# A change to a kernel

A Trainium2 kernel in raw Bass. Each change is traced through the code before it is run; then its result is given, and at the end why.

## The inputs

From the reference program:

~~~python
kernel_name = 'mk_macaron_d1_jaxref_r8_22ae50'
~~~

The reference program's inputs, by name, type and shape:

~~~text
L0_attn_x: float32 [2, 1024, 128]
L0_attn_W_kv_down: float32 [128, 128]
L0_attn_W_k_up: float32 [128, 128]
L0_attn_W_v_up: float32 [128, 128]
L0_attn_W_q: float32 [128, 128]
L0_attn_W_q_rope: float32 [128, 32]
L0_attn_W_k_rope: float32 [128, 32]
L0_attn_W_o: float32 [128, 128]
L0_ffn_Wqkv: float32 [6, 128, 3072]
L0_ffn_q_scale: float32 [6, 64]
L0_ffn_k_scale: float32 [6, 64]
L0_ffn_Wo: float32 [6, 1024, 128]
L0_ffn_ln_g: float32 [6, 128]
L0_ffn_ln_b: float32 [6, 128]
L0_ffn_W1: float32 [6, 128, 682]
L0_ffn_b1: float32 [6, 682]
L0_ffn_W2: float32 [6, 341, 128]
L0_ffn_b2: float32 [6, 128]
~~~

## The kernel

This version passes the check below. Parts that the changes do not touch are left out, as marked.

~~~python
import concourse.bass as bass
from concourse import mybir
from contextlib import ExitStack
import numpy as np
B, T, D = 2, 1024, 128
P = 128
NT = T // P
DEPTH, HEADS, DH, WIN = 6, 16, 64, 32
INNER = HEADS * DH
PAIRS = HEADS // 2
NW = P // WIN
F = int(D * 4 * 2 / 3)
FP = [min(P, F - P * j) for j in range(-(-F // P))]
NF = len(FP)
UNITS = B * NT
CHUNK = 512
CHUNKS = B * T // CHUNK
QK_SCALE = 8.0
MA_H, MA_D, MA_R = 16, 8, 32
MA_SCALE = float(MA_D + MA_R) ** -0.5
NEG = -3.0e38
CREDIT = 4
def macaron_program(nc, x_in, wqkv_in, wo_in, w1_in, w2_in, vec_in, scale_in, ma_down_in, ma_heads_in,
# ... lines 24 to 27 left out
    with ctx:
        def sb(name, shape, dt=fp32):
            return ctx.enter_context(nc.sbuf_tensor(name, shape, dt))
        def sem(name):
            return ctx.enter_context(nc.semaphore(name))
# ... lines 33 to 44 left out
        def bank(b, n=1):
            return psum[:, 512 * b:512 * (b + n)]
        w_const, w_attn, w_out, w_ffn = sem("w_const"), sem("w_attn"), sem("w_out"), sem("w_ffn")
        kept = [sem("kept0"), sem("kept1")]
        xs_ready, qk_ready, v_ready = sem("xs_ready"), sem("qk_ready"), sem("v_ready")
        lo_ready, w_hi, w_split = sem("lo_ready"), sem("w_hi"), sem("w_split")
# ... lines 51 to 58 stand in the diff
        diag_ready, rb_ready, xn_ready = sem("diag_ready"), sem("rb_ready"), sem("xn_ready")
        w1_ready, gel_ready, hid_ready = sem("w1_ready"), sem("gel_ready"), sem("hid_ready")
        w2_ready, x_ready, var_step, aff_step = sem("w2_ready"), sem("x_ready"), sem("var_step"), sem("aff_step")
        set_up, ln_step, ln_ready, ln_T = sem("set_up"), sem("ln_step"), sem("ln_ready"), sem("ln_T")
        flat_ready, flat_T = sem("flat_ready"), sem("flat_T")
        stored = sem("stored")
        w_rot, w_global, k_ones = sem("w_rot"), sem("w_global"), sem("k_ones")
        c_made, c_kept, turn_made, turn_mul = sem("c_made"), sem("c_kept"), sem("turn_made"), sem("turn_mul")
        turn_sum, turn_hi, turn_split = sem("turn_sum"), sem("turn_hi"), sem("turn_split")
        turn_k_sent, turn_q_spread = sem("turn_k_sent"), sem("turn_q_spread")
        heads_made, heads_hi, heads_split = sem("heads_made"), sem("heads_hi"), sem("heads_split")
        heads_sent, gv_made, gv_kept = [sem("heads_sent0"), sem("heads_sent1")], sem("gv_made"), sem("gv_kept")
        s_made, top_kept, tops_turned, top_hi = sem("s_made"), sem("top_kept"), sem("tops_turned"), sem("top_hi")
        top_split, tops_sent = sem("top_split"), sem("tops_sent")
        st_made, gp_made, go_made, go_kept = sem("st_made"), sem("gp_made"), sem("go_made"), sem("go_kept")
        gpack_made, gover_made, gon_made = sem("gpack_made"), sem("gover_made"), sem("gon_made")
        gturn_made, gon_turned = sem("gturn_made"), sem("gon_turned")
        gout_made, gx_added, go_clear = sem("gout_made"), sem("gx_added"), sem("go_clear")
        passed_sp, passed_pool = sem("passed_sp"), sem("passed_pool")
# ... lines 78 to 90 stand in the diff
            return 4 if c else 1
        def spread_bank(c):
            return 4 if c else 2
        def down_bank(c):
            return 5 if c + 1 < CHUNKS else 7
        def kept_by(layer, i, n):
            return (layer * NT + 2 * i + n // 2 + 1) * 16
        def plain(eng):
            eng.sem_inc(passed_sp if eng is nc.sync else passed_pool, 1)
        def rsqrt(v, x, tmp, step, first, op0, c0, op1, c1, between=()):
            u, h, a, y = tmp
            n = [0]
            pieces = iter(between)
            def link(ins):
                ins.then_inc(step, 1)
                n[0] += 1
                piece = next(pieces, None)
                if piece:
                    piece()
                v.wait_ge(step, first + n[0])
            if op1 is None:
                link(v.tensor_scalar(h, x, c0, -0.5, op0, ALU.mult))
                link(v.tensor_scalar(y.bitcast(i32), h.bitcast(i32), -0.5,
                                     1597463007.0 - 2.0 ** 30 - 2.0 ** 22, ALU.mult, ALU.add))
            else:
                link(v.tensor_scalar(u, x, c0, c1, op0, op1))
                v.tensor_scalar(h, u, -0.5, None, ALU.mult)
                link(v.tensor_scalar(y.bitcast(i32), u.bitcast(i32), -0.5, 1597463007.0, ALU.mult, ALU.add))
            for _ in range(3):
                link(v.tensor_tensor(a, y, h, ALU.mult))
                link(v.tensor_tensor(a, a, y, ALU.mult))
                link(v.scalar_tensor_tensor(y, a, 1.5, y, ALU.add, ALU.mult))
        RSQRT = 11
        with nc.sbuf_tensor("mask_f", [P, NT * 2 * WIN], fp32) as mask_f, nc.Block() as block:
# ... lines 125 to 131 left out
            def _(v):
                for s in counted["vector"]:
                    v.sem_inc(s, CREDIT)
# ... lines 135 to 145 left out
            def _(a):
                for s in counted["scalar"]:
                    a.sem_inc(s, CREDIT)
            @block.tensor
            def _(pe):
                for s in counted["tensor"]:
                    pe.sem_inc(s, CREDIT)
            @block.gpsimd
            def _(g):
                for s in counted["gpsimd"]:
                    g.sem_inc(s, CREDIT)
                g.memset(Y[:], 0.0).then_inc(set_up, 1)
        ln_count = [0]
        def normalise(v, ln_x, ln_q):
# ... lines 160 to 173 left out
            v.tensor_tensor(ln_x, ln_x, ln_s[3][:].unsqueeze(2).broadcast_to(wide),
                            ALU.mult).then_inc(ln_ready, 1)
# ... lines 176 to 181 left out
        def window_half(half, scope):
            L0 = DEPTH * half
            def sb(name, shape, dt=fp32):
                return scope.enter_context(nc.sbuf_tensor(f"{name}{half}", shape, dt))
            X = sb("X", [P, B, T + 4])
# ... lines 187 to 191 left out
            def cut(*shape):
                n = int(np.prod(shape))
                v = pool[:, at[0]:at[0] + n]
                at[0] += n
                names = "abcd"[:len(shape)]
                if len(shape) > 1:
                    v = v.rearrange(f"p ({' '.join(names)}) -> p {' '.join(names)}",
                                    **dict(zip(names[1:], shape[1:])))
                return v
            wo = cut(PAIRS, D)
            w1 = cut(2 * F)
            w2 = cut(NF, D)
            vec = cut(2 * NF + 3)
            scales = cut(4 * DH)
            turn = cut(NT, 4, DH)
            xs = cut(2, P)
            wqkv = pool[:, at[0]:at[0] + 3 * INNER]
            sq = cut(2 * INNER)
            qn = cut(2, HEADS, DH)
# ... lines 211 to 217 stand in the diff
            v_last = [cut(INNER) for _ in range(2)]
            S = cut(HEADS, 2 * WIN)
            top, total, over = cut(HEADS), cut(HEADS), cut(HEADS)
            pT = cut(HEADS, P)
            pT_last = cut(HEADS, WIN)
            turned_P = cut(HEADS, 2 * WIN)
            oT = cut(PAIRS, P)
# ... lines 225 to 232 left out
            ln_x, ln_q = cut(B * NT, D), cut(B * NT, D)
            def load_projections(sp, l):
                sp.dma_start(wqkv, wqkv_in[bass.ds(l, 1)].rearrange("a p n -> p (a n)")).then_inc(w_attn, 16)
                sp.dma_start(scales, scale_in[bass.ds(l, 1)].rearrange("a p n -> p (a n)")).then_inc(w_attn, 16)
            def round_weights(copy, layer):
                copy(wqkv_hi[:], wqkv).then_inc(w_hi, 1)
            def rest_of_weights(g, layer):
                g.wait_ge(w_hi, done(layer))
# ... lines 241 to 248 stand in the diff
                                  ALU.mult).then_inc(turn_ready, 1)
                eng.wait_ge(turn_ready, done(layer))
            with nc.Block() as block:
                @block.gpsimd
                def _(g):
                    for t in kT + v_last + V + [pT, pT_last]:
# ... lines 255 to 262 left out
                def _(v):
# ... lines 264 to 267 left out
                    v.wait_ge(w_attn, (L0 + 1) * 32)
# ... lines 269 to 273 left out
                def _(a):
                    a.wait_ge(w_attn, (L0 + 1) * 32)
# ... lines 276 to 288 left out
            with nc.Block() as block:
                @block.sync
                def _(sp):
                    def layer(l):
                        U0, C0 = (l + L0) * UNITS, (l + L0) * CHUNKS
                        sp.wait_ge(wo_ready, done(U0 - 1))
                        plain(sp)
                        sp.dma_start(wo, wo_in[bass.ds(l, 1)].rearrange("a p c n -> p (a c) n")).then_inc(w_out, 16)
                        sp.wait_ge(x_ready, done(C0 - 1))
                        plain(sp)
# ... lines 299 to 306 stand in the diff
                                plain(sp)
# ... lines 308 to 320 stand in the diff
                @block.tensor
                def _(pe):
                    with pe.Fori(0, DEPTH) as l:
                        U0, C0 = (l + L0) * UNITS, (l + L0) * CHUNKS
                        def output(V0, k):
                            pe.wait_ge(o_out, done(V0 + k, 2, 1))
# ... lines 327 to 330 left out
                        def turned_scores(V0, i, k, v_behind, between=None, middle=None):
                            U = V0 + k
                            pe.wait_ge(rot_ready, done(U, 2, 0))
                            if isinstance(i, int) and i == 0 and k == 0:
                                pe.wait_ge(x_ready, done(C0 - 1))
                            for p in range(4):
                                if p == 1:
                                    pe.wait_ge(o_out, done(U - 2, 2, 1))
                                if p == 2:
                                    if middle:
                                        middle()
                                    pe.wait_ge(rot_ready, done(U, 2, 1))
                                if p >= 2:
                                    pe.wait_ge(t_out, done(U, 4, p - 2))
                                for j in range(4):
                                    c = 4 * (p % 2) + j
                                    last = pe.transpose(bank(7 - p % 2)[:, P * j:P * j + P],
                                                        rot[:, p // 2, 2 * c:2 * c + 2, :], ident)
                                last.then_inc(t_ready, 1)
                            if between:
# ... lines 351 to 357 stand in the diff
                            pe.wait_ge(k_kept, done(U))
                            for c in range(PAIRS):
                                if c % 4 == 0:
                                    pe.wait_ge(t_out, done(U, 4, 2 + c // 4))
                                for w in range(NW):
                                    o = bank(4 + c // 4)[WIN * w:WIN * w + WIN, P * (c % 4):P * (c % 4) + P]
                                    last = pe.matmul(o, qT[:, c, WIN * w:WIN * w + WIN],
                                                     kT[k % 2][:, c, :, WIN * w:WIN * w + 2 * WIN],
                                                     start=False, stop=(c % 4 == 3))
# ... lines 367 to 373 stand in the diff
                                r = 64 * (h % 2)
                                o = bank(6 + h // 8)[r:r + 64, P * (h // 2 % 4):P * (h // 2 % 4) + P]
                                pe.matmul(o, V[k % 4][:, DH * h:DH * h + DH], pT[:, h, :], start=True, stop=False)
                                last = pe.matmul(o[:, 0:WIN], v_last[k % 2][:, DH * h:DH * h + DH],
                                                 pT_last[:, h, :], start=False, stop=True)
                            last.then_inc(o_ready, 1)
                        def step(i, k, has):
                            U = U0 + 4 * i + k
                            def three_passes(o, c):
                                pe.matmul(o, xs_lo[:, k % 2, :], wqkv_hi[:, c], start=True, stop=False)
                                pe.matmul(o, xs_hi[:, k % 2, :], wqkv_lo[:, c], start=False, stop=False)
# ... lines 385 to 391 stand in the diff
                                    last = three_passes(bank(4 + j), slice(2 * INNER + 512 * j,
                                                                           2 * INNER + 512 * j + 512))
                                if 1 in parts:
                                    last.then_inc(v_ready, 1)
                            early = has(1) and not has(2)
                            if early:
                                v_products()
                            if has(0):
                                if k == 0:
                                    pe.wait_ge(w_split, done(l + L0))
                                pe.wait_ge(lo_ready, done(U))
                                for j in range(4):
                                    if j % 2 == 0:
                                        pe.wait_ge(qn_ready, done(U - 1, 2, j // 2))
# ... lines 406 to 412 left out
                            if has(3):
                                pe.wait_ge(o_out, done(U - 3, 2, 0))
                            def behind():
                                if k == 3:
                                    pe.wait_ge(w_out, (l + L0 + 1) * 16)
                                pe.wait_ge(t_out, done(U - 1, 4, 2))
# ... lines 419 to 423 left out
                        def mean(c):
                            pe.wait_ge(y_ready, done(U0 + 2 * (4 * (c // 2) + 3) + c % 2))
                            if c == 0:
                                pe.wait_ge(qn_ready, done(U0 + UNITS - 1, 2, 1))
                            else:
                                pe.wait_ge(hid_ready, done(C0 + c - 2, NF, 1))
                            pe.matmul(bank(mean_bank(c)), mean_w[:], Y[:, c % 2, CHUNK * (c // 2):CHUNK * (c // 2) + CHUNK],
                                      start=True, stop=True).then_inc(mu_ready, 1)
# ... lines 432 to 438 stand in the diff
                                last = pe.matmul(bank(var_bank(c))[:, j:j + 1], fsq[:, P * j:P * j + P], mean_w[:, 0:1],
                                                 start=True, stop=True)
                            last.then_inc(var_ready, 1)
                        def spread(c):
# ... lines 443 to 464 left out
                        W0 = U0 + 12
                        mean(0)
                        values(W0, 3, 1)
                        def behind():
                            variance(0)
                            pe.wait_ge(t_out, done(W0 + 3, 4, 2))
                            output(W0, 1)
                        pe.wait_ge(o_out, done(W0 + 1, 2, 0))
# ... lines 473 to 475 left out
                        pe.wait_ge(w_ffn, (l + L0 + 1) * 48)
# ... lines 477 to 495 left out
                def _(a):
                    with a.Fori(0, DEPTH) as l:
                        U0, C0 = (l + L0) * UNITS, (l + L0) * CHUNKS
                        def take(i, n):
# ... lines 500 to 506 left out
                            a.copy(xs_hi[:, n % 2, :], X[:, n % 2, bass.ds(t * P, P)]).then_inc(xs_ready, 1)
                        def turned(U, k, parts):
                            a.wait_ge(s_ready, done(U - 1))
                            for p in parts:
                                a.wait_ge(t_ready, done(U, 4, p))
                                if p < 2:
                                    a.copy(qT[:, 4 * p:4 * p + 4, :].rearrange("p c t -> p (c t)"),
                                           bank(7 - p)).then_inc(t_out, 1)
                                    continue
                                if p == 2:
                                    a.wait_ge(k_kept, done(U))
                                c = 4 * (p - 2)
                                for r in range(2):
                                    last = a.copy(kT[k % 2][64 * r:64 * r + 64, c:c + 4, r, WIN:WIN + P],
# ... lines 521 to 539 stand in the diff
                            for j in (1, 0):
                                a.copy(oT[:, 4 * j:4 * j + 4, :].rearrange("p c t -> p (c t)"),
                                       bank(6 + j)).then_inc(o_out, 1)
                        take(0, 0)
                        def step(i, k, has):
                            U = U0 + 4 * i + k
                            if has(0):
                                for q in range(2):
                                    a.wait_ge(qk_ready, done(U, 2, q))
                                    if q == 0:
                                        a.wait_ge(qn_ready, done(U - 1, 2, 0))
# ... lines 551 to 557 stand in the diff
                                products(U0 + 4 * i + k - 3)
                            if has(1):
                                turned(U0 + 4 * i + k - 1, k - 1, (0, 1, 2) if has(3) else ())
                            if has(0):
                                a.wait_ge(v_ready, done(U))
                                a.wait_ge(o_ready, done(U - 4))
                                if k >= 2:
                                    a.wait_ge(kept[k % 2], kept_by(l + L0, i, k - 2))
# ... lines 566 to 584 stand in the diff
                            if c + 1 < CHUNKS:
                                squares_of(c + 1)
                            for j in range(NF):
                                C = C0 + c
                                a.wait_ge(w1_ready, done(C, NF, j))
                                a.wait_ge(hid_ready, done(C, NF, j - 2))
# ... lines 591 to 598 stand in the diff
                def _(g):
                    def layer(l):
                        U0 = (l + L0) * UNITS
                        def rest(U, k):
                            g.wait_ge(xs_ready, done(U))
                            plain(g)
                            g.tensor_tensor(xs_lo[:, k % 2, :], xs[:, k % 2, :], xs_hi[:, k % 2, :],
                                            ALU.subtract).then_inc(lo_ready, 1)
                        def keep(U, k):
                            g.wait_ge(s_ready, done(U - 2))
                            b = kT[k % 2]
                            plain(g)
                            g.tensor_copy(b[:, :, :, 0:WIN], b[:, :, :, P:P + WIN]).then_inc(k_kept, 1)
                        def step(i, k, has):
                            U = U0 + 4 * i + k
                            if has(1):
                                keep(U - 1, k - 1)
                            if has(-1):
                                rest(U + 1, k + 1)
# ... lines 618 to 636 stand in the diff
                    with g.Fori(0, DEPTH - 1) as l:
                        layer(l)
                        g.wait_ge(v_ready, done((l + L0) * UNITS + UNITS - 1))
                        g.wait_ge(w_attn, (l + L0 + 2) * 32)
                        plain(g)
                        round_weights(g.tensor_copy, l + L0 + 1)
                        rest_of_weights(g, l + L0 + 1)
# ... lines 644 to 646 left out
                def _(v):
                    with v.Fori(0, DEPTH) as l:
                        U0, C0 = (l + L0) * UNITS, (l + L0) * CHUNKS
                        def probabilities(U):
                            def sums(part):
                                hs = slice(8 * part, 8 * part + 8)
                                if part == 0:
                                    v.wait_ge(p_ready, done(U))
                                v.tensor_reduce(total[:, hs], S[:, hs, :], AX.X, ALU.add).then_inc(soft_step, 1)
                            def over_sums():
                                v.wait_ge(soft_step, done(U, 5, 2))
                                v.reciprocal(over, total).then_inc(soft_step, 1)
                            def normal_part(part):
                                hs = slice(4 * part, 4 * part + 4)
                                if part == 0:
                                    v.wait_ge(soft_step, done(U, 5, 3))
                                ins = v.tensor_tensor(S[:, hs, :], S[:, hs, :], over[:, hs].unsqueeze(2)
                                                      .broadcast_to([P, 4, 2 * WIN]), ALU.mult)
                                if part == 3:
                                    ins.then_inc(soft_step, 1)
                            def turn_part(part):
# ... lines 668 to 674 stand in the diff
                            return ([lambda: sums(0), lambda: sums(1), over_sums]
                                    + [lambda part=part: normal_part(part) for part in range(4)]
                                    + [lambda part=part: turn_part(part) for part in range(4)])
                        def residual(U, i, k):
                            t, s = 2 * i + k // 2, k % 2
                            v.wait_ge(wo_ready, done(U))
                            v.tensor_tensor(Y[0:64, s, bass.ds(t * P, P)], bank(7)[0:64, 0:P],
# ... lines 682 to 699 stand in the diff
                                                           sq[:, INNER * q:INNER * (q + 1)].rearrange(
# ... lines 701 to 725 stand in the diff
                            v.tensor_tensor(xc, Y[:, c % 2, CHUNK * (c // 2):CHUNK * (c // 2) + CHUNK], bank(mean_bank(c)),
                                            ALU.subtract).then_inc(xc_ready, 1)
                        def deviation(c, between=()):
                            v.wait_ge(var_ready, done(C0 + c))
                            rsqrt(v, bank(var_bank(c))[:, 0:CHUNK // P], var, var_step, done(C0 + c, RSQRT, -1),
                                  ALU.mult, 1.0, ALU.add, 1e-5, between=between)
# ... lines 732 to 734 left out
                        def normal(c):
                            v.wait_ge(rb_ready, done(C0 + c))
                            v.tensor_tensor(xn, xc, bank(spread_bank(c)), ALU.mult).then_inc(aff_step, 1)
                            v.wait_ge(aff_step, done(C0 + c))
                            v.tensor_scalar(xn, xn, vec[:, 2 * NF:2 * NF + 1], vec[:, 2 * NF + 1:2 * NF + 2],
                                            ALU.mult, ALU.add).then_inc(xn_ready, 1)
                        def hidden(c, j):
                            m = FP[j]
                            v.wait_ge(gel_ready, done(C0 + c, NF, j))
                            v.wait_ge(w2_ready, done(C0 + c - 1))
                            v.scalar_tensor_tensor(hid[j][0:m, :], bank(2 * (j % 2))[0:m, :], vec[0:m, j:j + 1],
                                                   gel[j % 2][0:m, :], ALU.add, ALU.mult).then_inc(hid_ready, 1)
                        def result(c):
                            b, at0 = c % 2, CHUNK * (c // 2)
                            v.wait_ge(w2_ready, done(C0 + c))
                            for r in range(2):
                                rows = slice(64 * r, 64 * r + 64)
                                last = v.scalar_tensor_tensor(
                                    X[rows, b, at0 + r:at0 + r + CHUNK], bank(down_bank(c))[rows, :],
                                    vec[rows, 2 * NF + 2:2 * NF + 3], Y[rows, b, at0 + r:at0 + r + CHUNK],
                                    ALU.add, ALU.add)
                            last.then_inc(x_ready, 1)
                        W0 = U0 + 12
                        centre(0)
                        for piece in probabilities(W0 + 2):
                            piece()
# ... lines 761 to 767 stand in the diff
                        for c in range(CHUNKS):
                            more = c + 1 < CHUNKS
                            if more:
                                centre(c + 1)
                            hidden(c, 0)
                            if c < 2:
                                residual(W0 + 2 + c, 3, 2 + c)
# ... lines 775 to 781 left out
            with nc.Block() as block:
                @block.scalar
                def _(a):
                    for b in range(B):
                        a.copy(Y[0:64, b, 0:T], X[0:64, b, 0:T])
                        a.copy(Y[64:128, b, 0:T], X[64:128, b, 1:T + 1]).then_inc(flat_ready, 1)
# ... lines 788 to 801 left out
        def global_attention():
# ... lines 803 to 839 left out
            def make_keys(b, within):
# ... lines 841 to 850 left out
                def send(eng, s, q, rows):
                    n = 8 * b + 4 * s + q
                    eng.wait_ge(heads_split, H0 + CH * (4 * s + q + 1))
                    for i in rows:
                        eng.dma_start((k_st, q_st)[s][TR:TR + HR, 4 * q + i, :].bitcast(fp32),
                                      head_st[n % 2][WIN * i:WIN * i + HR, :].bitcast(fp32)).then_inc(heads_sent[n % 2], 16)
                with nc.Block() as block:
# ... lines 858 to 888 left out
                    def _(a):
                        for c in range(CH):
                            a.wait_ge(c_made, CH * b + c + 1)
                            a.copy(g_c[:, cols(c)], bank(c)).then_inc(c_kept, 1)
                        for s in range(2):
                            for q in range(4):
                                for d in range(CH):
# ... lines 896 to 899 left out
                                    a.copy(head_h[u % 2][:], bank(4 + u % 3)).then_inc(heads_hi, 1)
                                if q % 2 == 0:
# ... lines 902 to 905 left out
                                    a.copy(turn_h[:], turn_a[m % 2][:]).then_inc(turn_hi, 1)
# ... lines 907 to 913 left out
                    def _(v):
                        for s in range(2):
                            for q in range(4):
                                m = M0 + CH * s + q // 2
                                n = 8 * b + 4 * s + q
                                if q % 2 == 0:
# ... lines 920 to 923 left out
                                    v.tensor_tensor(turn_b[m % 2][:], bank(3)[0:TR, :], g_tab[:, 1, cols(q // 2)],
                                                    ALU.mult).then_inc(turn_mul, 1)
                                for d in range(CH):
# ... lines 927 to 930 left out
                                    v.scalar_tensor_tensor(head_st[n % 2][:, cols(d)], head_h[u % 2][:], g_lo[:, 2 + s:3 + s],
                                                           bank(4 + u % 3), ALU.mult, ALU.add).then_inc(heads_split, 1)
                                if q % 2 == 0:
# ... lines 934 to 938 left out
                                    v.scalar_tensor_tensor(turn_st[:, cols(q // 2)], turn_h[:], g_lo[0:TR, s:s + 1],
                                                           turn_a[m % 2][:], ALU.mult, ALU.add).then_inc(turn_split, 1)
# ... lines 941 to 963 left out
            SUPER = NT // 2
            UNIT = 2 * MA_H
            slots = [(s, quad, jp) for s in range(SUPER) for quad in range(4) for jp in range(s + 1)]
            NS = len(slots)
# ... lines 968 to 985 left out
            def attend(b, within):
# ... lines 987 to 994 left out
                U0, S0, E0, Q0, X0 = UNIT * SUPER * b, SUPER * b, 4 * NS * b, 4 * SUPER * b, NT * b
                with nc.Block() as block:
# ... lines 997 to 1110 left out
                    def _(a):
# ... lines 1112 to 1116 left out
                        def exponents(slot, i):
                            s, quad, jp = slots[slot]
                            e = E0 + 4 * slot + i
                            a.wait_ge(st_made, e + 1)
                            if NS * b + slot >= 2:
                                a.wait_ge(go_made, NS * b + slot - 1)
                            m = 2 * P * 2 if jp < s else 3 * P
                            a.activation(P_T[slot % 2][:, i].rearrange("p a b -> p (a b)")[:, 0:m], bank(4 + e % 2)[:, 0:m],
                                         ACT.Exp, scale=MA_SCALE).then_inc(gp_made, 1)
# ... lines 1126 to 1147 left out
                    def _(v):
# ... lines 1149 to 1174 left out
                        def add(s):
# ... lines 1176 to 1220 left out
def window_tables():
# ... lines 1222 to 1228 left out
    scale = (base[None, :] ** power[:, None]).astype(f)
    scale = np.concatenate([scale, scale], -1)
# ... lines 1231 to 1233 left out
    tab = np.stack([cos * s8, cos / scale, sin * s8, sin / scale], 1).astype(f)
# ... lines 1235 to 1246 left out
def global_rotary():
# ... lines 1248 to 1251 left out
    tab = np.stack([np.concatenate([cos, cos]), np.concatenate([-sin, sin])], 1).astype(f)
    return np.ascontiguousarray(np.concatenate([tab] * 3))
def low_rows():
    r = np.arange(P)
    turn, head = r // MA_R, r % WIN // MA_D
    return np.ascontiguousarray(-np.stack([turn == 2, turn == 1, head == 2, head == 1], 1).astype(np.float32))
def kernel(**inputs):
# ... lines 1259 to 1271 left out
    sc = np.concatenate([qs, ks, swap(qs), swap(ks)], -1)
    heads = lambda a: a.reshape(D, 4, 4, 1, MA_D)
# ... lines 1274 to 1297 left out
~~~

## The check

Each version is built for the chip and then run in the instruction-level simulator with its race detector on. The run must end, and the outputs must be finite and agree with the reference within bounds. A version can fail by a data race, a semaphore race, a deadlock, NaN or inf, wrong values, a read of memory that it has not written, or a refusal by the build. The simulator fills memory that was never written with NaN and refuses most reads of bytes that still belong to an earlier tile.

## Change 1, to the kernel above

~~~diff
--- before.py
+++ after.py
@@ -51,8 +51,8 @@
         sq_ready, qn_ready, cos_ready = sem("sq_ready"), sem("qn_ready"), sem("cos_ready")
         sin_ready, rot_ready, turn_ready = sem("sin_ready"), sem("rot_ready"), sem("turn_ready")
         t_ready, t_out, v_out = sem("t_ready"), sem("t_out"), sem("v_out")
-        k_kept, s_ready, s_taken, p_ready = sem("k_kept"), sem("s_ready"), sem("s_taken"), sem("p_ready")
-        block_ready, pt_ready = sem("block_ready"), sem("pt_ready")
+        k_kept, s_ready, top_ready, p_ready = sem("k_kept"), sem("s_ready"), sem("top_ready"), sem("p_ready")
+        block_ready, pt_sent = sem("block_ready"), sem("pt_sent")
         o_ready, o_out, wo_ready, y_ready = sem("o_ready"), sem("o_out"), sem("wo_ready"), sem("y_ready")
         norm_step, soft_step = sem("norm_step"), sem("soft_step")
         mu_ready, xc_ready, fsq_ready, var_ready = sem("mu_ready"), sem("xc_ready"), sem("fsq_ready"), sem("var_ready")
@@ -78,13 +78,15 @@
         counted = {
             "tensor": [qk_ready, v_ready, t_ready, s_ready, o_ready, wo_ready, mu_ready, var_ready,
                        rb_ready, w1_ready, w2_ready],
-            "scalar": [xs_ready, sq_ready, v_out, t_out, p_ready, pt_ready, o_out, fsq_ready, gel_ready],
-            "vector": [qn_ready, cos_ready, s_taken, block_ready, y_ready, norm_step, soft_step,
+            "scalar": [xs_ready, sq_ready, v_out, t_out, p_ready, pt_sent, o_out, fsq_ready, gel_ready],
+            "vector": [qn_ready, cos_ready, top_ready, block_ready, y_ready, norm_step, soft_step,
                        xc_ready, diag_ready, xn_ready, hid_ready, x_ready, var_step, aff_step],
             "gpsimd": [lo_ready, w_hi, w_split, sin_ready, rot_ready, turn_ready, k_kept],
         }
         def done(unit, per=1, part=0):
             return unit * per + part + 1 + CREDIT
+        def pt_by(unit):
+            return (unit + 1) * 16 * 2 * NW + CREDIT
         def mean_bank(c):
             return 3 if c else 0
         def var_bank(c):
@@ -211,7 +213,9 @@
             by_cos = cut(2, HEADS, DH)
             rot = cut(2, HEADS, DH)
             ss = cut(2 * HEADS)
-            nwt = [cut(2 * HEADS) for _ in range(4)]
+            nwt = [cut(2 * HEADS) for _ in range(3)]
+            norm = [cut(2 * HEADS) for _ in range(4)]
+            lift = [cut(HEADS) for _ in range(2)]
             qT = cut(PAIRS, P)
             kT = [cut(PAIRS, 2, WIN + P) for _ in range(2)]
             V = [cut(INNER) for _ in range(4)]
@@ -241,8 +245,8 @@
                 plain(g)
                 g.tensor_tensor(wqkv_lo[:], wqkv, wqkv_hi[:], ALU.subtract).then_inc(w_split, 1)
             def tables(eng, layer):
-                eng.wait_ge(cos_ready, done(layer * UNITS - 1, 2, 1))
-                eng.wait_ge(sin_ready, done(layer * UNITS - 1, 2, 1))
+                eng.wait_ge(cos_ready, done(layer * UNITS - 1))
+                eng.wait_ge(sin_ready, done(layer * UNITS - 1))
                 eng.tensor_tensor(turn.rearrange("p t a e -> p t (a e)"),
                                   rotary[:].rearrange("p t a e -> p t (a e)"),
                                   scales.unsqueeze(1).broadcast_to([P, NT, 4 * DH]),
@@ -299,8 +303,22 @@
                         sp.dma_start(w1, w1_in[bass.ds(l, 1)].rearrange("a p n -> p (a n)")).then_inc(w_ffn, 16)
                         sp.dma_start(w2, w2_in[bass.ds(l, 1)].rearrange("a p c n -> p (a c) n")).then_inc(w_ffn, 16)
                         sp.dma_start(vec, vec_in[bass.ds(l, 1)].rearrange("a p n -> p (a n)")).then_inc(w_ffn, 16)
+                        def diagonal(U):
+                            sp.wait_ge(block_ready, done(U))
+                            plain(sp)
+                            sp.wait_ge(o_ready, done(U - 1))
+                            plain(sp)
+                            sp.dma_start(pT_last[96:128, :, :], turned_P[0:WIN, :, 0:WIN]).then_inc(pt_sent, 16)
+                            for w in range(NW):
+                                rows = slice(WIN * w, WIN * w + WIN)
+                                if w:
+                                    sp.dma_start(pT[WIN * (w - 1):WIN * w, :, rows],
+                                                 turned_P[rows, :, 0:WIN]).then_inc(pt_sent, 16)
+                                sp.dma_start(pT[rows, :, rows], turned_P[rows, :, WIN:2 * WIN]).then_inc(pt_sent, 16)
                         def step(i, k, has):
                             U = U0 + 4 * i + k
+                            if has(2):
+                                diagonal(U - 2)
                             if has(0):
                                 sp.wait_ge(o_ready, done(U - 2))
                                 sp.wait_ge(v_out, done(U - 2))
@@ -308,13 +326,15 @@
                                 sp.dma_start(v_last[k % 2][96:128, :],
                                              V[(k - 2) % 4][96:128, :]).then_inc(kept[k % 2], 16)
                         attention(sp, step)
+                        diagonal(U0 + UNITS - 2)
+                        diagonal(U0 + UNITS - 1)
                     with sp.Fori(0, DEPTH - 1) as l:
                         layer(l)
                         last = (l + L0) * UNITS + UNITS - 1
                         sp.wait_ge(turn_ready, done(l + L0))
                         plain(sp)
-                        sp.wait_ge(sin_ready, done(last, 2, 1))
-                        sp.wait_ge(cos_ready, done(last, 2, 1))
+                        sp.wait_ge(sin_ready, done(last))
+                        sp.wait_ge(cos_ready, done(last))
                         plain(sp)
                         load_projections(sp, l + 1)
                     layer(DEPTH - 1)
@@ -351,7 +371,7 @@
                                 between()
                             pe.wait_ge(v_out, done(U + 1 if v_behind else U))
                             if not v_behind:
-                                pe.wait_ge(s_taken, done(U - 1))
+                                pe.wait_ge(p_ready, done(U - 1))
                             band = band_b[:, bass.ds(2 * i + k // 2, 1), :].broadcast_to([P, HEADS // 2, 2 * WIN])
                             for j in range(2):
                                 pe.matmul(bank(4 + j), ident_b[:], band, start=True, stop=False)
@@ -367,7 +387,7 @@
                             last.then_inc(s_ready, 1)
                         def values(V0, i, k):
                             U = V0 + k
-                            pe.wait_ge(pt_ready, done(U))
+                            pe.wait_ge(pt_sent, pt_by(U))
                             pe.wait_ge(y_ready, done(U - 1))
                             pe.wait_ge(kept[k % 2], kept_by(l + L0, i, k))
                             for h in range(HEADS):
@@ -385,7 +405,7 @@
                                 return pe.matmul(o, xs_hi[:, k % 2, :], wqkv_hi[:, c], start=False, stop=True)
                             def v_products(parts=range(2)):
                                 pe.wait_ge(lo_ready, done(U))
-                                pe.wait_ge(s_taken, done(U - 2))
+                                pe.wait_ge(p_ready, done(U - 2))
                                 if not has(2):
                                     pe.wait_ge(v_out, done(U - 1))
                                 for j in parts:
@@ -432,7 +452,7 @@
                         def variance(c):
                             pe.wait_ge(fsq_ready, done(C0 + c))
                             if c == 1:
-                                pe.wait_ge(s_taken, done(U0 + UNITS - 1))
+                                pe.wait_ge(p_ready, done(U0 + UNITS - 1))
                             if c > 1:
                                 pe.wait_ge(xn_ready, done(C0 + c - 1))
                             for j in range(CHUNK // P):
@@ -521,19 +541,13 @@
                                                   bank(7 - p % 2)[64 * r:64 * r + 64, :]
                                                   .rearrange("p (c t) -> p c t", c=4))
                                 last.then_inc(t_out, 1)
-                        def diagonal(U):
-                            a.wait_ge(block_ready, done(U))
-                            a.wait_ge(o_ready, done(U - 1))
-                            a.copy(pT_last[96:128, :, :], turned_P[0:WIN, :, 0:WIN])
-                            for w in range(NW):
-                                rows = slice(WIN * w, WIN * w + WIN)
-                                if w:
-                                    a.copy(pT[WIN * (w - 1):WIN * w, :, rows], turned_P[rows, :, 0:WIN])
-                                last = a.copy(pT[rows, :, rows], turned_P[rows, :, WIN:2 * WIN])
-                            last.then_inc(pt_ready, 1)
-                        def exponents(U):
-                            a.wait_ge(s_taken, done(U))
-                            a.activation(S, S, ACT.Exp).then_inc(p_ready, 1)
+                        def exponents(U, n):
+                            a.wait_ge(top_ready, done(U))
+                            a.wait_ge(block_ready, done(U - 1))
+                            for h in range(HEADS):
+                                last = a.activation(S[:, h, :], bank(4 + h // 8)[:, 2 * WIN * (h % 8):2 * WIN * (h % 8 + 1)],
+                                                    ACT.Exp, bias=lift[n % 2][:, h:h + 1], scale=norm[n % 4][:, h:h + 1])
+                            last.then_inc(p_ready, 1)
                         def products(U):
                             a.wait_ge(o_ready, done(U))
                             a.wait_ge(wo_ready, done(U - 1))
@@ -551,7 +565,7 @@
                                     a.activation(sq[:, INNER * q:INNER * (q + 1)], bank(2 * q, 2),
                                                  ACT.Square).then_inc(sq_ready, 1)
                             if has(2):
-                                exponents(U0 + 4 * i + k - 2)
+                                exponents(U0 + 4 * i + k - 2, k - 2)
                             if has(-1):
                                 take(i, k + 1)
                             if has(3):
@@ -566,19 +580,16 @@
                                 a.copy(V[k % 4], bank(4, 2)).then_inc(v_out, 1)
                             if has(1):
                                 turned(U0 + 4 * i + k - 1, k - 1, (3,) if has(3) else range(4))
-                            if has(2):
-                                diagonal(U0 + 4 * i + k - 2)
                         attention(a, step)
                         def squares_of(c):
                             a.wait_ge(xc_ready, done(C0 + c))
                             a.activation(fsq, xc, ACT.Square).then_inc(fsq_ready, 1)
                         last = U0 + UNITS - 1
-                        exponents(last - 1)
+                        exponents(last - 1, UNITS - 2)
                         products(last - 2)
                         squares_of(0)
                         turned(last, UNITS - 1, range(4))
-                        diagonal(last - 1)
-                        exponents(last)
+                        exponents(last, UNITS - 1)
                         products(last - 1)
                         a.wait_ge(w_ffn, (l + L0 + 1) * 48)
                         for c in range(CHUNKS):
@@ -591,8 +602,6 @@
                                 m = FP[j]
                                 a.activation(gel[j % 2][0:m, :], bank(2 * (j % 2) + 1)[0:m, :], ACT.Gelu,
                                              bias=vec[0:m, NF + j:NF + j + 1]).then_inc(gel_ready, 1)
-                                if c == 0 and j == 1:
-                                    diagonal(last)
                             if c == 0:
                                 products(last)
                 @block.gpsimd
@@ -618,19 +627,20 @@
                             if has(0):
                                 t = 2 * i + k // 2
                                 hd = DH // 2
-                                for q in range(2):
-                                    g.wait_ge(qn_ready, done(U, 2, q))
-                                    g.wait_ge(t_ready, done(U - 1, 4, 2 * q + 1))
-                                    plain(g)
-                                    for r in range(2):
-                                        tab = turn[:, bass.ds(t, 1), 2 + q, hd * r:hd * r + hd].broadcast_to(
-                                            [P, HEADS, hd])
-                                        last = g.tensor_tensor(rot[:, q, :, hd * r:hd * r + hd],
-                                                               qn[:, q, :, hd * (1 - r):hd * (2 - r)], tab, ALU.mult)
-                                    last.then_inc(sin_ready, 1)
-                                    g.wait_ge(sin_ready, done(U, 2, q))
-                                    g.wait_ge(cos_ready, done(U, 2, q))
-                                    g.tensor_tensor(rot[:, q], rot[:, q], by_cos[:, q], ALU.add).then_inc(rot_ready, 1)
+                                g.wait_ge(qn_ready, done(U, 2, 0))
+                                plain(g)
+                                g.tensor_tensor(rot[:, 0], rot[:, 0], by_cos[:, 0], ALU.add).then_inc(rot_ready, 1)
+                                g.wait_ge(qn_ready, done(U, 2, 1))
+                                g.wait_ge(t_ready, done(U - 1, 4, 3))
+                                plain(g)
+                                for r in range(2):
+                                    tab = turn[:, bass.ds(t, 1), 3, hd * r:hd * r + hd].broadcast_to([P, HEADS, hd])
+                                    last = g.tensor_tensor(rot[:, 1, :, hd * r:hd * r + hd],
+                                                           qn[:, 1, :, hd * (1 - r):hd * (2 - r)], tab, ALU.mult)
+                                last.then_inc(sin_ready, 1)
+                                g.wait_ge(sin_ready, done(U))
+                                g.wait_ge(cos_ready, done(U))
+                                g.tensor_tensor(rot[:, 1], rot[:, 1], by_cos[:, 1], ALU.add).then_inc(rot_ready, 1)
                         rest(U0, 0)
                         attention(g, step)
                         keep(U0 + UNITS - 1, UNITS - 1)
@@ -668,7 +678,7 @@
                                 hs = slice(4 * part, 4 * part + 4)
                                 if part == 0:
                                     v.wait_ge(soft_step, done(U, 5, 4))
-                                    v.wait_ge(pt_ready, done(U - 1))
+                                    v.wait_ge(pt_sent, pt_by(U - 1))
                                 ins = v.transpose(turned_P[:, hs, :], S[:, hs, :])
                                 if part == 3:
                                     ins.then_inc(block_ready, 1)
@@ -682,18 +692,31 @@
                                             X[0:64, s, bass.ds(t * P, P)], ALU.add)
                             v.tensor_tensor(Y[64:128, s, bass.ds(t * P + 1, P)], bank(7)[64:128, 0:P],
                                             X[64:128, s, bass.ds(t * P + 1, P)], ALU.add).then_inc(y_ready, 1)
-                        def less_top(U):
+                        def raise_top(U, n):
                             sc = bank(4, 2).rearrange("p (h e) -> p h e", e=2 * WIN)
                             v.wait_ge(s_ready, done(U))
                             v.tensor_reduce(top, sc, AX.X, ALU.max).then_inc(soft_step, 1)
                             v.wait_ge(soft_step, done(U, 5, 0))
-                            v.wait_ge(block_ready, done(U - 1))
-                            v.tensor_tensor(S, sc, top.unsqueeze(2).broadcast_to([P, HEADS, 2 * WIN]),
-                                            ALU.subtract).then_inc(s_taken, 1)
+                            v.scalar_tensor_tensor(lift[n % 2], top, -1.0, norm[n % 4][:, 0:HEADS],
+                                                   ALU.mult, ALU.mult).then_inc(top_ready, 1)
                         def step(i, k, has):
                             U = U0 + 4 * i + k
                             if has(0):
                                 t = 2 * i + k // 2
+                                hd = DH // 2
+                                tab = lambda q, part: turn[:, bass.ds(t, 1), q, part].broadcast_to(
+                                    [P, HEADS, part.stop - part.start])
+                                heads = lambda b: bank(b, 2).rearrange("p (h e) -> p h e", e=DH)
+                                if k == 0:
+                                    v.wait_ge(turn_ready, done(l + L0))
+                                v.wait_ge(rot_ready, done(U - 1, 2, 0))
+                                v.wait_ge(t_ready, done(U - 1, 4, 1))
+                                v.wait_ge(sq_ready, done(U, 2, 0))
+                                v.tensor_tensor(by_cos[:, 0], heads(0), tab(0, slice(0, DH)), ALU.mult)
+                                for r in range(2):
+                                    to, of = slice(hd * r, hd * r + hd), slice(hd * (1 - r), hd * (2 - r))
+                                    last = v.tensor_tensor(rot[:, 0, :, to], heads(0)[:, :, of], tab(2, to), ALU.mult)
+                                last.then_inc(qn_ready, 1)
                                 for q in range(2):
                                     v.wait_ge(sq_ready, done(U, 2, q))
                                     last = v.tensor_reduce(ss[:, HEADS * q:HEADS * (q + 1)],
@@ -701,25 +724,19 @@
                                                                "p (h e) -> p h e", e=DH), AX.X, ALU.add)
                                 last.then_inc(norm_step, 1)
                                 v.wait_ge(norm_step, done(U, RSQRT + 1, 0))
-                                rsqrt(v, ss, nwt, norm_step, done(U, RSQRT + 1, 0), ALU.max, 1e-24, None, None,
+                                rsqrt(v, ss, nwt + [norm[k % 4]], norm_step, done(U, RSQRT + 1, 0), ALU.max, 1e-24, None, None,
                                       between=probabilities(U - 2) if has(2) else ())
-                                v.wait_ge(sin_ready, done(U - 1, 2, 1))
-                                v.wait_ge(cos_ready, done(U - 1, 2, 1))
-                                for q in range(2):
-                                    v.tensor_tensor(qn[:, q], bank(2 * q, 2).rearrange("p (h e) -> p h e", e=DH),
-                                                    nwt[3][:, HEADS * q:HEADS * (q + 1)].unsqueeze(2)
-                                                    .broadcast_to([P, HEADS, DH]), ALU.mult).then_inc(qn_ready, 1)
+                                v.wait_ge(sin_ready, done(U - 1))
+                                v.wait_ge(cos_ready, done(U - 1))
+                                v.tensor_tensor(qn[:, 1], heads(2), norm[k % 4][:, HEADS:2 * HEADS].unsqueeze(2)
+                                                .broadcast_to([P, HEADS, DH]), ALU.mult).then_inc(qn_ready, 1)
                                 if has(3):
                                     residual(U - 3, i, k - 3)
-                                if k == 0:
-                                    v.wait_ge(turn_ready, done(l + L0))
                                 v.wait_ge(qn_ready, done(U, 2, 1))
                                 v.wait_ge(rot_ready, done(U - 1, 2, 1))
-                                for q in range(2):
-                                    tab = turn[:, bass.ds(t, 1), q, :].broadcast_to([P, HEADS, DH])
-                                    v.tensor_tensor(by_cos[:, q], qn[:, q], tab, ALU.mult).then_inc(cos_ready, 1)
+                                v.tensor_tensor(by_cos[:, 1], qn[:, 1], tab(1, slice(0, DH)), ALU.mult).then_inc(cos_ready, 1)
                             if has(1):
-                                less_top(U - 1)
+                                raise_top(U - 1, k - 1)
                         attention(v, step)
                         def centre(c):
                             v.wait_ge(mu_ready, done(C0 + c))
@@ -761,7 +778,7 @@
                         deviation(0)
                         residual(W0 + 1, 3, 1)
                         v.wait_ge(w_ffn, (l + L0 + 1) * 48)
-                        less_top(W0 + 3)
+                        raise_top(W0 + 3, 3)
                         normal(0)
                         for piece in probabilities(W0 + 3):
                             piece()
~~~

### Trace

1. Hunks in order.
   - Names: `s_taken` becomes `top_ready`, and `pt_ready` becomes `pt_sent`.
   - `counted` follows the renames. `pt_by(unit)` = 128(unit+1)+4.
   - Buffers: `nwt` has 3 cuts, with new `norm` (4) and `lift` (2).
   - `tables` and sync waits: `cos_ready` and `sin_ready` count 1 per unit.
   - Sync: `diagonal` as 8 DMAs on `pT`, `pT_last` and `turned_P`.
   - Tensor: waits on `p_ready` and `pt_sent`.
   - Scalar: `exponents` reads banks 4 and 5 with `norm` and `lift`; its `diagonal` is gone.
   - Gpsimd: the q half is only an add; the k half keeps the sine product.
   - Vector: the turn waits on `pt_sent`; `raise_top` replaces `less_top`; q rotation from banks 0 and 1 comes first; `qn`, `by_cos` and `cos_ready` remain for k only.

2. `pt_sent` count. One DMA goes to `pT_last`; w=0 gives 1, and w=1..3 give 2 each. That is 1+1+6 = 8 DMAs, and 8·16 = 128 = 16·2·NW. Unit 0 ends at 132 = `pt_by(0)`. `pt_by(-1)` = 4 is the credit. The top value is 192·128+4 = 24580. Can unit U+1's increments meet the wait for U? `turn_part` of U+1 first waits `pt_by(U)`, and sync's DMAs wait `block_ready` of U+1. Only one diagonal is in flight, so the shared-semaphore warning of the Trainium skill's "DMA: Bandwidth & Descriptors" is respected. That page also says a DMA semaphore should be 0 at first use; this one starts at 4. The count still needs all 128 of a unit, so the printed waits keep their meaning.

3. DMA shapes: `pT[rows, :, rows]` is 32 partitions × 16 × 32, and the source `turned_P[rows, :, WIN:2 * WIN]` is the same. Partitions are in dim 0 only. The destination `pT` is protected by `o_ready` of U-1, and `turned_P` by `pt_by(U-1)`. Values wait `pt_by(U)`. This closes.

4. Sync deadlock? Step U: `diagonal(U-2)` needs `block_ready(U-2)` (vector step U), then the kept DMA needs `o_ready(U-2)`, whose values need only `diagonal(U-2)` and an older kept. Then comes `diagonal(U-1)`. The tail issues U0+14 and U0+15 after the loop, and the `w_ffn` load was issued at the layer top. No cycle is found.

5. Vector step U now opens with waits on `rot_ready(U-1,0)` and `t_ready(U-1,1)`. Can tensor reach transposes 0 and 1 of U-1? The printed waits ahead of them include `qn_ready(U-1)`, `lo_ready(U)`, `p_ready(U-2)`, `rot_ready(U-1,0)` and `o_out(U-3)`. The last needs `pt_sent(U-3)` and `y_ready(U-4)`, both from vector step U-1 work. No step-U vector result is needed, so it closes. Those two waits also cover rewriting `rot[:, 0]` and `by_cos[:, 0]`.

6. Rotation arithmetic. The removed code used table `2 + q` for sine with halves swapped; the new one uses `tab(2, to)` with `heads(0)[:, :, of]`, the same halves. Rotation is linear, so the q norm can move to the exponent: exp(n·s − n·top), with `lift` = −top·n. Score rows are query tokens (`qT[:, c, WIN*w...]` lands on partitions WIN·w), and `norm[:, h]` is per token and head. The maximum stays the maximum because n > 0. The mask, `NEG` = -3.0e38, is also multiplied by n; on the chip an overflow to −inf would give exp = 0, while the check can fail by inf.

7. `norm[k % 4]`: unit U writes the slot of U-4. Vector waited for `p_ready(U-4)` in step U-2, so scalar's reads are over. `lift[n % 2]` for U replaces U-2's, and `p_ready(U-2)` was waited on earlier. The indices agree: 14 % 4 = 2, 15 % 4 = 3. `soft_step` part 0 covers `top`, and the `norm_step` links cover `norm`.

8. `S`: `exponents(U)` waits `block_ready(U-1)`, the last read of the former `S`. Banks 4 and 5: vector's maximum precedes `top_ready`, and tensor's rewrites wait `p_ready`. In the tail, bank 5 for chunk 0's down projection needs `hid_ready`, hence `gel_ready`, which scalar produces after `exponents(last)`. This closes.

9. `qn_ready` moved. Its part 0 for unit U used to be incremented by the first normalising product, after both reductions of `sq` and the whole rsqrt chain. Now vector issues `by_cos[:, 0]`, two `rot` products, `last.then_inc(qn_ready, 1)`, and only then `v.tensor_reduce(ss[:, HEADS * q:...], sq[...])`. Who relied on part 0?
   - Tensor, for banks 0 and 1: vector's reads of them precede the increment, and scalar's square of them precedes `sq_ready(U,0)`, which vector awaited. Safe.
   - Scalar: `if q == 0: a.wait_ge(qn_ready, done(U - 1, 2, 0))` before `a.activation(sq[:, 0:INNER], bank(0, 2), Square)`. This guards `sq` half 0 against the reduction for U-1, and that reduction now comes after the increment.

10. Numbers for U = 1 in layer 0. Scalar waits `qk_ready(1,0)` = 2+0+1+4 = 7 and `qn_ready(0,0)` = 5. Vector raises `qn_ready` from 4 to 5 at the end of the q product of unit 0, with the reduction of `sq[:, 0:1024]` still to run. The other wait is `qk_ready(1,0)`: tensor's printed waits ahead of it are `lo_ready(1)`, `p_ready(-1)`, `v_out(0)` and again `qn_ready(0,0)`. `v_out(0)` is scalar's own. `lo_ready(1)` comes from `rest(U0+1)`, which gpsimd issues before its unit-0 rotation. None follows the reduction.

11. Does another path order it in the middle, say U = 6? Before its square, scalar has waited for step-5 events: `top_ready(3)`, `block_ready(2)`, `o_ready(2)`, transposes of unit 4 and `v_ready(5)`. Their vector sources are in step 4 or earlier, or at most the start of step 5. `lo_ready(6)` on gpsimd follows the rotation of unit 4, not 5. Tensor's `qn_ready(5,0)` is again the early increment. Half 1 of `sq` is safe: `qk_ready(6,1)` needs `qn_ready(5,1)`, which follows the reductions. Half 0 is not. The interior of `take` and the left-out lines after tensor's `qn_ready` wait could only help with a wait of another kind; none is printed, and the line directly guarding the square is the moved one.

12. Is there a value effect? Three-pass products for unit 1 take far longer than one reduction, so the numbers may stay right in time. The accesses still have no happens-before edge: vector reads `sq` half 0 for U-1 while scalar may write it for U. The architecture page of the Trainium skill says engines are independent unless a semaphore stands between them.

13. Remaining: k-side `sin_ready` and `cos_ready` are 1 per unit and all printed waits use `done(U)` alike; `rot_ready` stays at 2 per unit. `rot[:, 1]` waits `t_ready(U-1,3)`. Each product has at most one PSUM input. The growth is (7+2·... ) small: `nwt` loses 32 floats, `norm` adds 128 and `lift` adds 32, net 128 floats = 512 B per partition.

14. Ranking: the unordered write of `sq[:, 0:INNER]` against the preceding unit's reduction is met already at unit 1 and on every unit after. The non-zero start of `pt_sent` is a lesser doubt. The forecast is a data race reported on `sq`.

Verdict before the run: it fails with a data race (chance of passing: 14 in 100).

### Result

The version failed with a data race.

~~~text
RaceCondition: Single-core race (core 0)
WRITE(pool0) without proper synchronization with prior op READ(pool0) which is DVE instruction #33, but this WRITE is only synchronized with DVE instructions through #32.
Prior Instruction I-3633 : DVE TensorReduce wait:S[sq_ready]>=R[DVE_tmp_3626] out=[dt.float32@pool0_set+12851:[[36200, 128], [1, 16]]] in=[dt.float32@pool0_set+4659:[[36200, 128], [64, 16], [1, 64]]] op=AluOpType.add axis=AxisListType.X 
Current Instruction I-2269 : ACT Activation wait:S[qn_ready]>=R[Activation_tmp_2230] out=[dt.float32@pool0_set+4659:[[36200, 128], [1, 1024]]] in=[dt.float32@psum_set:[[4096, 128], [1, 1024]], 0, 1, 0] func=ActivationFunctionType.Square  update:S[sq_ready]++1
~~~

## Trying a fix

Steps 9 and 10 found this fault. In the message, the prior DVE `TensorReduce` reads the 16 by 64 floats at 4659, which is `sq` half 0. The ACT `Square` writes the same 1024 floats, ordered only through DVE instruction #32 while the read is #33. The guard must count `qn_ready` part 1, which follows both reductions.

~~~diff
--- before.py
+++ after.py
@@ -562,5 +562,5 @@
                                     a.wait_ge(qk_ready, done(U, 2, q))
                                     if q == 0:
-                                        a.wait_ge(qn_ready, done(U - 1, 2, 0))
+                                        a.wait_ge(qn_ready, done(U - 1, 2, 1))
                                     a.activation(sq[:, INNER * q:INNER * (q + 1)], bank(2 * q, 2),
                                                  ACT.Square).then_inc(sq_ready, 1)
~~~

Part 1 of `qn_ready` for U-1 is raised after both reductions, so half 0 is free. Unit 0 waits for 4, which is the credit. No cycle shows: vector needs only scalar's work through step U-1 to raise it, and tensor's second projection half already waits for the same count. Other readers of part 0 need only banks 0 and 1 or `rot`. The risk left is a second fault around `pt_sent`, the new exponent or left-out lines. Chance of passing: 82 in 100.

The patched version passed the check.

The run confirms the edge for `sq` half 0; the version was not run on a chip. The patch adds more order than needed: part 1 also follows the rsqrt chain, its `between` pieces and two waits, giving up scalar's overlap with them. "must count `qn_ready` part 1" is false: a count raised by the second reduction would do. "need only banks 0 and 1 or `rot`" is false: gpsimd also reads `by_cos[:, 0]`, written before part 0.

## Why change 1 failed

The deciding rule, from the message, is that a write must be synchronised with the prior read. Before the change, part 0 of `qn_ready` sat on the first normalising product, behind both reductions, so scalar's wait protected `sq` half 0. The architecture page of the Trainium skill calls unsynchronised access by engines a real hazard, so a chip could take wrong sums; not run.

The trace in hindsight. The forecast was right. Steps 9 and 10 decided it: the moved increment, then 7 and 5 as the values scalar waits for at unit 1, both correct on recount.

Step 14 is false in "on every unit after". At a layer's first unit, such as 16, scalar has already passed `exponents(last, UNITS - 1)`. Its `top_ready` comes from `raise_top(W0 + 3, 3)`, after unit 15's reductions.

Step 1 is false in saying that `by_cos` remains for k only: vector still writes `by_cos[:, 0]` and gpsimd adds it to `rot[:, 0]`, as step 5 itself assumes. Step 4 is false in "need only": `values` for U-2 also waits for `y_ready` of U-3, which vector raises in step U. Neither slip touches the verdict.

Step 12's "far longer" is a guess. Half 0 likely takes 6 matmuls of 512 columns, near 1.3 µs warm if bf16, against at least 1.07 µs for a 1024-element reduction.

Step 11 touches left-out lines and says so. The `pt_sent` doubt (credit 4 before its first DMA) stands in the patched version too; only the simulator accepted it.

To carry over. When an increment moves earlier on its engine, list every wait on that semaphore and every buffer each wait guarded, and check that the last read or write of each buffer still precedes the increment, or that another wait orders it.
